# A change to a kernel

A Trainium2 kernel in Tile for eight cores. Each change is traced through the code before it is run; then its result is given, and at the end why.

## The reference

~~~python
import numpy as np
import jax
import jax.numpy as jnp
def _softmax(x, axis=-1):
    return jax.nn.softmax(x, axis=axis)
def _gelu(x):
    return jax.nn.gelu(x, approximate=True)
def _silu(x):
    return jax.nn.silu(x)
def _sigmoid(x):
    return jax.nn.sigmoid(x)
def _layernorm(x, axis=-1, eps=1e-5):
    m = jnp.mean(x, axis=axis, keepdims=True)
    v = jnp.var(x, axis=axis, keepdims=True)
    return (x - m) / jnp.sqrt(v + eps)
def _scatter_add(tgt, idx, src, axis=0):
    return tgt.at[idx].add(src)
def _segment_sum(src, seg, n):
    return jax.ops.segment_sum(src, seg, n)
kernel_name = 'mk_adj_preln_d2_adj_128_77babb'
def setup_float32(seed: int = 0):
    np.random.seed(seed)
    _w = jnp.asarray
    def _rec_inputs():
        import jax
        import jax.numpy as jnp
        _gk = jax.random.key(0)
        x = 7.22e-05 + 1 * jax.random.normal(jax.random.fold_in(_gk, 1), (8, 2048, 128), jnp.float32)
        _a = jax.random.bernoulli(jax.random.fold_in(_gk, 2), 0.0078125, (2048, 2048))
        _a = jnp.logical_or(_a, jnp.swapaxes(_a, -1, -2))
        _a = jnp.logical_or(_a, jnp.eye(2048, dtype=bool))
        _af = _a.astype(jnp.float32)
        _af = _af * jax.random.uniform(jax.random.fold_in(_gk, 3), (2048, 2048), jnp.float32, 0.05, 0.000976562)
        adj = _af
        return x, adj
    x, adj = _rec_inputs()
    def _L0_gnn_setup():
        import jax, jax.numpy as jnp
        import numpy as np
        B, N, F_IN, F_OUT, ORDERS = (32, 2048, 128, 128, 2)
        NUM_MATRICES = 2 * ORDERS + 1
        def _cheb_hops(x0, A, orders):
            hops = []
            x1 = jnp.einsum('bnf,nw->bwf', x0, A)
            hops.append(x1)
            xk_1, xk_2 = (x1, x0)
            for _ in range(2, orders + 1):
                x2 = 2.0 * jnp.einsum('bnf,nw->bwf', xk_1, A) - xk_2
                hops.append(x2)
                xk_1, xk_2 = (x2, xk_1)
            return hops
        key = jax.random.key(0)
        k1, k2, k3, k4, k5 = jax.random.split(key, 5)
        X = jax.random.normal(k1, (B, N, F_IN), dtype=jnp.float32)
        A1 = jax.random.uniform(k2, (N, N), dtype=jnp.float32) * (2.0 / N)
        A2 = jax.random.uniform(k3, (N, N), dtype=jnp.float32) * (2.0 / N)
        stdv = 1.0 / np.sqrt(F_OUT)
        Theta1 = jax.random.uniform(k4, (F_IN * NUM_MATRICES, F_OUT), dtype=jnp.float32, minval=-stdv, maxval=stdv)
        bias = jax.random.uniform(k5, (F_OUT,), dtype=jnp.float32, minval=-stdv, maxval=stdv)
        return {'X': X, 'A1': A1, 'A2': A2, 'Theta1': Theta1, 'bias': bias}
    _L0_gnn_all = _L0_gnn_setup()
    _L0_gnn_in = {k: v for k, v in _L0_gnn_all.items() if k in ('Theta1', 'bias', )}
    del _L0_gnn_all
    def _L1_gnn_setup():
        import jax, jax.numpy as jnp
        import numpy as np
        B, N, F_IN, F_OUT = (4, 4096, 128, 128)
        NEG_SLOPE = 0.2
        EDGE_PROB = 0.05
        key = jax.random.key(0)
        kx, ka, kw, ks, kd = jax.random.split(key, 5)
        x = jax.random.normal(kx, (B, N, F_IN), dtype=jnp.float32)
        a = (jax.random.uniform(ka, (N, N)) < EDGE_PROB).astype(jnp.float32)
        a = a.at[jnp.arange(N), jnp.arange(N)].set(1.0)
        bw = float(np.sqrt(6.0 / (F_IN + F_OUT)))
        w = jax.random.uniform(kw, (F_IN, F_OUT), minval=-bw, maxval=bw, dtype=jnp.float32)
        ba = float(np.sqrt(6.0 / (1 + F_OUT)))
        a_src = jax.random.uniform(ks, (F_OUT,), minval=-ba, maxval=ba, dtype=jnp.float32)
        a_dst = jax.random.uniform(kd, (F_OUT,), minval=-ba, maxval=ba, dtype=jnp.float32)
        return {'x': x, 'a': a, 'w': w, 'a_src': a_src, 'a_dst': a_dst}
    _L1_gnn_all = _L1_gnn_setup()
    _L1_gnn_in = {k: v for k, v in _L1_gnn_all.items() if k in ('w', 'a_src', 'a_dst', )}
    del _L1_gnn_all
    return {
        "x": x,
        "adj": adj,
        "L0_gnn_Theta1": _L0_gnn_in["Theta1"],
        "L0_gnn_bias": _L0_gnn_in["bias"],
        "L1_gnn_w": _L1_gnn_in["w"],
        "L1_gnn_a_src": _L1_gnn_in["a_src"],
        "L1_gnn_a_dst": _L1_gnn_in["a_dst"],
    }
def reference_float32(x, adj, L0_gnn_Theta1, L0_gnn_bias, L1_gnn_w, L1_gnn_a_src, L1_gnn_a_dst):
    import jax
    import jax.numpy as jnp
    def _L0_gnn_ref(X, A1, A2, Theta1, bias):
        import jax, jax.numpy as jnp
        import numpy as np
        B, N, F_IN, F_OUT, ORDERS = (32, 2048, 128, 128, 2)
        NUM_MATRICES = 2 * ORDERS + 1
        def _cheb_hops(x0, A, orders):
            hops = []
            x1 = jnp.einsum('bnf,nw->bwf', x0, A)
            hops.append(x1)
            xk_1, xk_2 = (x1, x0)
            for _ in range(2, orders + 1):
                x2 = 2.0 * jnp.einsum('bnf,nw->bwf', xk_1, A) - xk_2
                hops.append(x2)
                xk_1, xk_2 = (x2, xk_1)
            return hops
        xs = [X] + _cheb_hops(X, A1, ORDERS) + _cheb_hops(X, A2, ORDERS)
        x = jnp.stack(xs, axis=2)
        b, n = (X.shape[0], X.shape[1])
        x = x.reshape(b, n, -1)
        out = jax.nn.relu(x @ Theta1 + bias)
        return out
    def _L1_gnn_ref(x, a, w, a_src, a_dst):
        import jax, jax.numpy as jnp
        import numpy as np
        B, N, F_IN, F_OUT = (4, 4096, 128, 128)
        NEG_SLOPE = 0.2
        EDGE_PROB = 0.05
        h = jnp.einsum('bnf,fo->bno', x, w)
        e_src = jnp.einsum('bno,o->bn', h, a_src)
        e_dst = jnp.einsum('bno,o->bn', h, a_dst)
        e = jax.nn.leaky_relu(e_src[:, :, None] + e_dst[:, None, :], negative_slope=NEG_SLOPE)
        mask = (a > 0)[None, :, :]
        e = jnp.where(mask, e, -jnp.inf)
        alpha = jax.nn.softmax(e, axis=-1)
        out = jnp.einsum('bij,bjo->bio', alpha, h)
        return out
    h = jnp.maximum(_layernorm(x, axis=-1), 0.0)
    x = x + _L0_gnn_ref(h, adj, adj, L0_gnn_Theta1, L0_gnn_bias)
    h = jnp.maximum(_layernorm(x, axis=-1), 0.0)
    x = x + _L1_gnn_ref(h, adj, L1_gnn_w, L1_gnn_a_src, L1_gnn_a_dst)
    return x
_drawn_inputs = setup_float32
def setup_float32(seed=0):
    import zlib
    import numpy as np
    out = dict(_drawn_inputs(seed))
    spreads = {}
    factors = {}
    for name, (base, spread) in spreads.items():
        noise = np.random.default_rng([zlib.crc32(name.encode()), seed]).standard_normal(out[name].shape)
        drawn = base * np.exp(spread * noise) if base else spread * noise
        out[name] = jnp.asarray(drawn.astype(out[name].dtype))
    for name, factor in factors.items():
        out[name] = (out[name] * factor).astype(out[name].dtype)
    return out
def setup_inputs():
    return {k: jnp.asarray(v).astype(jnp.bfloat16) for k, v in setup_float32(0).items()}
def reference(**inputs):
    out = reference_float32(**{k: v.astype(jnp.float32) for k, v in inputs.items()})
    return jax.tree.map(lambda v: v.astype(jnp.bfloat16), out)
~~~

## The kernel

This version passes the check below.

~~~python
from concourse import mybir, bass
A = mybir.AluOpType
AF = mybir.ActivationFunctionType
BF = mybir.dt.bfloat16
F32 = mybir.dt.float32
NB = 16
EPS = 1e-5
def input_shard_spec():
    return {"x": (("core_a", "core_b", "hbm"), None, None)}
def kernel(tc, ins, outs):
    nc = tc.nc
    x, adj = ins["x"], ins["adj"]
    out = outs[0]
    def rows(ap):
        return ap.rearrange("(c p t) f -> p c t f", c=4, t=4)
    with tc.sbuf_pool(name="sb", bufs=1) as sb, tc.sbuf_pool(name="wk", bufs=3) as wk, \
            tc.psum_pool(name="pp", bufs=2) as pp:
        xs = sb.tile([128, NB, 128], BF, name="xs")
        pa_cm = tc.sbuf_pool(name="pa", bufs=1)
        pa = pa_cm.__enter__()
        a = pa.tile([128, NB, 2048], BF, name="a")
        for c in range(4):
            nc.sync.dma_start(out=xs[:, 4 * c:4 * c + 4, :], in_=rows(x[0])[:, c])
        av = rows(adj)
        for k in range(NB):
            nc.sync.dma_start(out=a[:, k, :], in_=av[:, k // 4, k % 4])
        th = sb.tile([128, 5, 128], BF, name="th")
        nc.scalar.dma_start(out=th[:], in_=ins["L0_gnn_Theta1"].rearrange("(m f) o -> f m o", m=5))
        wext = sb.tile([128, 129], BF, name="wext")
        nc.scalar.dma_start(out=wext[:, 0:128], in_=ins["L1_gnn_w"][:, :])
        bias = sb.tile([1, 128], BF, name="bias")
        nc.scalar.dma_start(out=bias[:], in_=ins["L0_gnn_bias"].rearrange("(a f) -> a f", a=1))
        asd = sb.tile([128, 2, 128], BF, name="asd")
        nc.scalar.dma_start(out=asd[:, 0, :], in_=ins["L1_gnn_a_src"].rearrange("(a f) -> a f", a=1).to_broadcast([128, 128]))
        nc.scalar.dma_start(out=asd[:, 1, :], in_=ins["L1_gnn_a_dst"].rearrange("(a f) -> a f", a=1).to_broadcast([128, 128]))
        idn = sb.tile([128, 128], BF, name="idn")
        nc.gpsimd.memset(idn[:], 0.0)
        nc.gpsimd.affine_select(out=idn[:], in_=idn[:], pattern=[[-1, 128]], compare_op=A.not_equal,
                                fill=1.0, base=0, channel_multiplier=1)
        ones = sb.tile([1, 128], BF, name="ones")
        nc.gpsimd.memset(ones[:], 1.0)
        zer = sb.tile([1, 258], BF, name="zer")
        nc.gpsimd.memset(zer[:], 0.0)
        mhalf = sb.tile([128, 4], F32, name="mhalf")
        nc.gpsimd.memset(mhalf[:], -0.5)
        t24 = wk.tile([128, 128], F32, name="t24")
        nc.vector.tensor_tensor(t24[:], th[:, 2, :], th[:, 4, :], A.add)
        thA = sb.tile([128, 128], BF, name="thA")
        nc.vector.tensor_tensor(thA[:], th[:, 0, :], t24[:], A.subtract)
        thB = sb.tile([128, 128], BF, name="thB")
        nc.vector.tensor_tensor(thB[:], th[:, 1, :], th[:, 3, :], A.add)
        thC = sb.tile([128, 128], BF, name="thC")
        nc.vector.tensor_scalar(thC[:], t24[:], 2.0, None, A.mult)
        wa = sb.tile([128, 2], F32, name="wa")
        for q in range(2):
            tmp = wk.tile([128, 128], F32, name="wtmp")
            nc.vector.tensor_tensor(tmp[:], wext[:, 0:128], asd[:, q, :], A.mult)
            nc.vector.reduce_sum(wa[:, q:q + 1], tmp[:], axis=mybir.AxisListType.X)
        nc.vector.tensor_copy(wext[:, 128:129], wa[:, 1:2])
        wsb = sb.tile([128, 128], BF, name="wsb")
        nc.vector.memset(wsb[:], 1.0)
        nc.vector.tensor_scalar(wsb[:], wsb[:], wa[:, 0:1], None, A.mult)
        def layernorm(src, dst):
            st = wk.tile([128, 4, 6], F32, name="st")
            mv = wk.tile([128, 4, 2], F32, name="mv")
            for t in range(4):
                nc.vector.bn_stats(st[:, t, :], src[:, t, :])
                nc.vector.bn_aggr(mv[:, t, :], st[:, t, :])
            ve = wk.tile([128, 4], F32, name="ve")
            nc.vector.tensor_scalar(ve[:], mv[:, :, 1], EPS, None, A.add)
            rs = wk.tile([128, 4], F32, name="rs")
            nc.gpsimd.tensor_tensor(rs[:], ve[:], mhalf[:], A.pow)
            tmp = wk.tile([128, 4, 128], BF, name="lnt")
            for t in range(4):
                nc.vector.tensor_scalar(tmp[:, t, :], src[:, t, :], mv[:, t, 0:1], rs[:, t:t + 1], A.subtract, A.mult)
            nc.vector.tensor_scalar(dst, tmp[:], 0.0, None, A.max)
        h0 = sb.tile([128, NB, 128], BF, name="h0")
        h0T = sb.tile([128, NB, 128], BF, name="h0T")
        for c in range(4):
            layernorm(xs[:, 4 * c:4 * c + 4, :], h0[:, 4 * c:4 * c + 4, :])
        mT = sb.tile([128, NB, 2048], BF, name="mT")
        wv = [a[:, k, :].rearrange("p (c q t) -> p c t q", c=4, t=4) for k in range(NB)]
        p1T = sb.tile([128, 2048], BF, name="p1T")
        p1v = p1T[:].rearrange("p (c q t) -> p c t q", c=4, t=4)
        with tc.psum_pool(name="p1", bufs=1) as p1:
            acc = [p1.tile([128, 512], F32, name=f"acc{q}") for q in range(4)]
            for k in range(NB):
                for q in range(4):
                    nc.tensor.matmul(acc[q][:], lhsT=h0[:, k, :], rhs=a[:, k, 512 * q:512 * q + 512],
                                     start=(k == 0), stop=(k == NB - 1))
                for hf in range(2):
                    pt = pp.tile([128, 8, 128], BF, name="pt")
                    for j in range(8):
                        jb = 8 * hf + j
                        nc.tensor.transpose(pt[:, j, :], wv[k][:, jb // 4, jb % 4, :], idn[:])
                    dst = mT[:, 8 * hf:8 * hf + 8, 128 * k:128 * k + 128]
                    nc.vector.tensor_scalar(dst, pt[:], 0.0, None, A.is_gt)
                if k % 8 == 7:
                    pt = pp.tile([128, 8, 128], BF, name="pt")
                    for j in range(8):
                        nc.tensor.transpose(pt[:, j, :], h0[:, k - 7 + j, :], idn[:])
                    nc.scalar.copy(h0T[:, k - 7:k + 1, :], pt[:])
            for q in range(4):
                (nc.vector.tensor_copy if q % 2 == 0 else nc.scalar.copy)(p1T[:, 512 * q:512 * q + 512], acc[q][:])
        Z = sb.tile([128, NB, 128], BF, name="Z")
        for c in range(4):
            pz = pp.tile([128, 4, 128], F32, name="pz")
            for t in range(4):
                nc.tensor.matmul(pz[:, t, :], lhsT=h0T[:, 4 * c + t, :], rhs=thB[:], start=True, stop=False)
                nc.tensor.matmul(pz[:, t, :], lhsT=p1v[:, c, t, :], rhs=thC[:], start=False, stop=True)
            (nc.vector.tensor_copy if c % 2 == 0 else nc.scalar.copy)(Z[:, 4 * c:4 * c + 4, :], pz[:])
        x1 = sb.tile([128, NB, 128], F32, name="x1")
        hh = sb.tile([128, NB, 129], BF, name="hh")
        dq = sb.tile([128, NB], F32, name="dq")
        dv = sb.tile([128, NB], F32, name="dv")
        r = sb.tile([128, 2048], BF, name="r")
        h2T = sb.tile([128, NB, 128], BF, name="h2T")
        for c in range(4):
            pz = pp.tile([128, 4, 128], F32, name="pz")
            for t in range(4):
                for k in range(NB):
                    nc.tensor.matmul(pz[:, t, :], lhsT=wv[k][:, c, t, :], rhs=Z[:, k, :], start=(k == 0), stop=False)
                nc.tensor.matmul(pz[:, t, :], lhsT=h0T[:, 4 * c + t, :], rhs=thA[:], start=False, stop=False)
                nc.tensor.matmul(pz[:, t, :], lhsT=ones[:], rhs=bias[:], start=False, stop=True)
            blk = slice(4 * c, 4 * c + 4)
            nc.vector.scalar_tensor_tensor(x1[:, blk, :], pz[:], 0.0, xs[:, blk, :], A.max, A.add)
            h2 = wk.tile([128, 4, 128], BF, name="h2")
            layernorm(x1[:, blk, :], h2[:])
            pt = pp.tile([128, 8, 128], BF, name="pt")
            for t in range(4):
                nc.tensor.transpose(pt[:, t, :], h2[:, t, :], idn[:])
            nc.scalar.copy(h2T[:, blk, :], pt[:, 0:4, :])
            ps = pp.tile([128, 4, 128], F32, name="pz")
            nc.tensor.matmul(ps[:].rearrange("p a b -> p (a b)"), lhsT=wsb[:], rhs=h2T[:, blk, :], start=True, stop=True)
            nc.scalar.activation(r[:, 512 * c:512 * c + 512], ps[:].rearrange("p a b -> p (a b)"), AF.Exp, scale=0.8)
            for hf in range(2):
                ph = pp.tile([128, 2, 129], F32, name="pz")
                for t in range(2):
                    nc.tensor.matmul(ph[:, t, :], lhsT=h2T[:, 4 * c + 2 * hf + t, :], rhs=wext[:], start=True, stop=True)
                b0 = 4 * c + 2 * hf
                nc.scalar.activation(dq[:, b0:b0 + 2], ph[:, :, 128], AF.Exp, scale=0.8)
                nc.scalar.activation(dv[:, b0:b0 + 2], ph[:, :, 128], AF.Exp, scale=0.2)
                for t in range(2):
                    nc.vector.tensor_scalar(hh[:, b0 + t, 0:128], ph[:, t, 0:128], dv[:, b0 + t:b0 + t + 1], None, A.mult)
                nc.gpsimd.tensor_copy(hh[:, b0:b0 + 2, 128], dv[:, b0:b0 + 2])
        for s in range(4):
            tiles = [(jc, s) for jc in range(s)] + [(s, ic) for ic in range(s)] + [(s, s)]
            for jc, ic in tiles:
                tt = wk.tile([128, 4, 512], BF, name="tt", bufs=4)
                for t in range(4):
                    jb = 4 * jc + t
                    nc.vector.tensor_scalar(tt[:, t, :], r[:, 512 * ic:512 * ic + 512], dq[:, jb:jb + 1], 1.0, A.mult, A.max)
                m = mT[:, 4 * jc:4 * jc + 4, 512 * ic:512 * ic + 512]
                nc.vector.tensor_tensor(m, m, tt[:], A.mult)
        pa_cm.__exit__(None, None, None)
        pe_cm = tc.sbuf_pool(name="pe", bufs=1)
        pe = pe_cm.__enter__()
        evs = [pe.tile([128, 8, 512], BF, name=f"ev{c}") for c in range(4)]
        ov = out[:, :, :].rearrange("r (c p t) f -> p r c (t f)", c=4, t=4)
        with tc.psum_pool(name="p2", bufs=2) as p2, \
                tc.collective(replica_groups=[list(range(8))], shared_outs=[e[:] for e in evs], sems=4) as cc:
            for ic in range(4):
                pg = [p2.tile([128, 2, 129], F32, name=f"pg{h}") for h in range(2)]
                for h in range(2):
                    nc.tensor.matmul(pg[h][:].rearrange("p a b -> p (a b)"), lhsT=zer[:, 0:128], rhs=zer[:],
                                     start=True, stop=False, skip_group_check=True)
                for jb in range(NB):
                    for t in range(4):
                        i0 = 512 * ic + 128 * t
                        nc.tensor.matmul(pg[t // 2][:, t % 2, :], lhsT=mT[:, jb, i0:i0 + 128], rhs=hh[:, jb, :],
                                         start=False, stop=(jb == NB - 1), skip_group_check=True)
                res = wk.tile([128, 4, 128], BF, name="res")
                for h in range(2):
                    rc = wk.tile([128, 2], F32, name="rc")
                    nc.vector.reciprocal(rc[:], pg[h][:, :, 128])
                    for t in range(2):
                        b = 4 * ic + 2 * h + t
                        nc.vector.scalar_tensor_tensor(res[:, 2 * h + t, :], pg[h][:, t, 0:128], rc[:, t:t + 1], x1[:, b, :], A.mult, A.add)
                inc = cc.remote_dma_broadcast_einops(evs[ic][:], res[:].rearrange("p a b -> p (a b)"),
                                                     remote_sem=cc.sems[ic], repeat="R p f -> S p R f")
                cc.wait_inc(cc.sems[ic], inc, acquire=[evs[ic][:]])
                nc.sync.dma_start(out=ov[:, :, ic, :], in_=evs[ic][:])
        pe_cm.__exit__(None, None, None)
~~~

## The check

Each version is built for the chip and then run in the instruction-level simulator with its race detector on. The run must end, and the outputs must be finite and agree with the reference within bounds. A version can fail by a data race, a semaphore race, a deadlock, NaN or inf, wrong values, a read of memory that it has not written, or a refusal by the build. The simulator fills memory that was never written with NaN and refuses most reads of bytes that still belong to an earlier tile. Tile gives a tile its slot at its first write; tiles of one tag take their slots in the order in which the code first writes them, while other ready work may be reordered; a deadlock over slots is found when the kernel is built.

## Change 1, to the kernel above

~~~diff
--- before.py
+++ after.py
@@ -1,38 +1,60 @@
-from concourse import mybir, bass
+from concourse import mybir, bass, libnrt
 A = mybir.AluOpType
 AF = mybir.ActivationFunctionType
 BF = mybir.dt.bfloat16
 F32 = mybir.dt.float32
 NB = 16
 EPS = 1e-5
+POOL_TT = {(1, 1), (1, 2), (2, 2), (0, 3), (2, 3)}
 def input_shard_spec():
     return {"x": (("core_a", "core_b", "hbm"), None, None)}
+def route(arm, dst_rank):
+    lg = arm.logical - arm.logical % 8 + dst_rank
+    lg %= libnrt.TRN2_NUM_CORES_PER_NODE
+    pd = libnrt.logical_to_physical_core_id(lg, arm.node_id_4, trn_type="TRN2")
+    ps = arm.pa.phys
+    pa = libnrt.PhysicalAddress.from_phys(pd)
+    assert pd // 8 == ps // 8
+    return pa, libnrt.get_dma_mask_from_physical(ps, pd)
+def arrivals(arm, dst_rank):
+    n = 0
+    base = arm.logical - arm.logical % 8
+    pd = libnrt.logical_to_physical_core_id((base + dst_rank) % 128, arm.node_id_4, trn_type="TRN2")
+    for r in range(8):
+        ps = libnrt.logical_to_physical_core_id((base + r) % 128, arm.node_id_4, trn_type="TRN2")
+        n += libnrt.get_dma_mask_from_physical(ps, pd).bit_count()
+    return n
 def kernel(tc, ins, outs):
     nc = tc.nc
     x, adj = ins["x"], ins["adj"]
     out = outs[0]
+    pid = nc.partition_id()
     def rows(ap):
         return ap.rearrange("(c p t) f -> p c t f", c=4, t=4)
+    evd = nc.dram_tensor("evd", [4, 8, 128, 512], BF)
+    groups = [list(range(8))]
     with tc.sbuf_pool(name="sb", bufs=1) as sb, tc.sbuf_pool(name="wk", bufs=3) as wk, \
             tc.psum_pool(name="pp", bufs=2) as pp:
         xs = sb.tile([128, NB, 128], BF, name="xs")
-        pa_cm = tc.sbuf_pool(name="pa", bufs=1)
-        pa = pa_cm.__enter__()
-        a = pa.tile([128, NB, 2048], BF, name="a")
+        a = [sb.tile([128, 2048], BF, name=f"a{k}") for k in range(NB)]
+        th = sb.tile([128, 5, 128], BF, name="th")
+        wext = sb.tile([128, 129], BF, name="wext")
+        bias = sb.tile([1, 128], BF, name="bias")
+        asd = sb.tile([128, 2, 128], BF, name="asd")
         for c in range(4):
             nc.sync.dma_start(out=xs[:, 4 * c:4 * c + 4, :], in_=rows(x[0])[:, c])
         av = rows(adj)
         for k in range(NB):
-            nc.sync.dma_start(out=a[:, k, :], in_=av[:, k // 4, k % 4])
-        th = sb.tile([128, 5, 128], BF, name="th")
-        nc.scalar.dma_start(out=th[:], in_=ins["L0_gnn_Theta1"].rearrange("(m f) o -> f m o", m=5))
-        wext = sb.tile([128, 129], BF, name="wext")
-        nc.scalar.dma_start(out=wext[:, 0:128], in_=ins["L1_gnn_w"][:, :])
-        bias = sb.tile([1, 128], BF, name="bias")
-        nc.scalar.dma_start(out=bias[:], in_=ins["L0_gnn_bias"].rearrange("(a f) -> a f", a=1))
-        asd = sb.tile([128, 2, 128], BF, name="asd")
-        nc.scalar.dma_start(out=asd[:, 0, :], in_=ins["L1_gnn_a_src"].rearrange("(a f) -> a f", a=1).to_broadcast([128, 128]))
-        nc.scalar.dma_start(out=asd[:, 1, :], in_=ins["L1_gnn_a_dst"].rearrange("(a f) -> a f", a=1).to_broadcast([128, 128]))
+            nc.sync.dma_start(out=a[k][:], in_=av[:, k // 4, k % 4])
+            if k == 2:
+                nc.sync.dma_start(out=th[:], in_=ins["L0_gnn_Theta1"].rearrange("(m f) o -> f m o", m=5))
+                nc.sync.dma_start(out=wext[:, 0:128], in_=ins["L1_gnn_w"][:, :])
+                nc.sync.dma_start(out=bias[:], in_=ins["L0_gnn_bias"].rearrange("(a f) -> a f", a=1))
+                nc.sync.dma_start(out=asd[:, 0, :], in_=ins["L1_gnn_a_src"].rearrange("(a f) -> a f", a=1).to_broadcast([128, 128]))
+                nc.sync.dma_start(out=asd[:, 1, :], in_=ins["L1_gnn_a_dst"].rearrange("(a f) -> a f", a=1).to_broadcast([128, 128]))
+        own = sb.tile([128, 2048], BF, name="own")
+        nc.sync.dma_start(out=own[:], in_=adj.rearrange("(s t) w -> s t w", t=4)[bass.ds((pid // 4 + 2) * 128, 128), bass.ds(pid % 4, 1), :]
+                          .rearrange("s a w -> s (a w)"))
         idn = sb.tile([128, 128], BF, name="idn")
         nc.gpsimd.memset(idn[:], 0.0)
         nc.gpsimd.affine_select(out=idn[:], in_=idn[:], pattern=[[-1, 128]], compare_op=A.not_equal,
@@ -41,8 +63,26 @@
         nc.gpsimd.memset(ones[:], 1.0)
         zer = sb.tile([1, 258], BF, name="zer")
         nc.gpsimd.memset(zer[:], 0.0)
-        mhalf = sb.tile([128, 4], F32, name="mhalf")
-        nc.gpsimd.memset(mhalf[:], -0.5)
+        epst = sb.tile([128, 1], F32, name="epst")
+        nc.gpsimd.memset(epst[:], EPS)
+        def layernorm(src, dst):
+            st = wk.tile([128, 4, 6], F32, name="st")
+            mv = wk.tile([128, 4, 2], F32, name="mv")
+            for t in range(4):
+                nc.vector.bn_stats(st[:, t, :], src[:, t, :])
+                nc.vector.bn_aggr(mv[:, t, :], st[:, t, :])
+            rs = wk.tile([128, 4], F32, name="rs")
+            nc.scalar.activation(rs[:], mv[:, :, 1], AF.Ln, bias=epst[:])
+            nc.scalar.activation(rs[:], rs[:], AF.Exp, scale=-0.5)
+            nm = wk.tile([128, 4], F32, name="nm")
+            nc.vector.scalar_tensor_tensor(nm[:], mv[:, :, 0], -1.0, rs[:], A.mult, A.mult)
+            for t in range(4):
+                nc.scalar.activation(dst[:, t, :], src[:, t, :], AF.Relu, bias=nm[:, t:t + 1], scale=rs[:, t:t + 1])
+        nc.scalar.preload_act_table_set("natural_log_exp_and_others")
+        h0 = [sb.tile([128, 4, 128], BF, name=f"h0_{c}") for c in range(4)]
+        h0T = [sb.tile([128, 8, 128], BF, name=f"h0T_{c}") for c in range(2)]
+        for c in range(4):
+            layernorm(xs[:, 4 * c:4 * c + 4, :], h0[c][:])
         t24 = wk.tile([128, 128], F32, name="t24")
         nc.vector.tensor_tensor(t24[:], th[:, 2, :], th[:, 4, :], A.add)
         thA = sb.tile([128, 128], BF, name="thA")
@@ -60,124 +100,167 @@
         wsb = sb.tile([128, 128], BF, name="wsb")
         nc.vector.memset(wsb[:], 1.0)
         nc.vector.tensor_scalar(wsb[:], wsb[:], wa[:, 0:1], None, A.mult)
-        def layernorm(src, dst):
-            st = wk.tile([128, 4, 6], F32, name="st")
-            mv = wk.tile([128, 4, 2], F32, name="mv")
-            for t in range(4):
-                nc.vector.bn_stats(st[:, t, :], src[:, t, :])
-                nc.vector.bn_aggr(mv[:, t, :], st[:, t, :])
-            ve = wk.tile([128, 4], F32, name="ve")
-            nc.vector.tensor_scalar(ve[:], mv[:, :, 1], EPS, None, A.add)
-            rs = wk.tile([128, 4], F32, name="rs")
-            nc.gpsimd.tensor_tensor(rs[:], ve[:], mhalf[:], A.pow)
-            tmp = wk.tile([128, 4, 128], BF, name="lnt")
-            for t in range(4):
-                nc.vector.tensor_scalar(tmp[:, t, :], src[:, t, :], mv[:, t, 0:1], rs[:, t:t + 1], A.subtract, A.mult)
-            nc.vector.tensor_scalar(dst, tmp[:], 0.0, None, A.max)
-        h0 = sb.tile([128, NB, 128], BF, name="h0")
-        h0T = sb.tile([128, NB, 128], BF, name="h0T")
-        for c in range(4):
-            layernorm(xs[:, 4 * c:4 * c + 4, :], h0[:, 4 * c:4 * c + 4, :])
-        mT = sb.tile([128, NB, 2048], BF, name="mT")
-        wv = [a[:, k, :].rearrange("p (c q t) -> p c t q", c=4, t=4) for k in range(NB)]
-        p1T = sb.tile([128, 2048], BF, name="p1T")
-        p1v = p1T[:].rearrange("p (c q t) -> p c t q", c=4, t=4)
+        mA = [[sb.tile([128, 4, 512], BF, name=f"mA{jc}{ic}") for ic in range(2)] for jc in range(4)]
+        mB = [sb.tile([128, 8, 512], BF, name=f"mB{jc}") for jc in range(4)]
+        wv = [a[k][:].rearrange("p (c q t) -> p c t q", c=4, t=4) for k in range(NB)]
+        wo = own[:].rearrange("p (c q t) -> p c t q", c=4, t=4)
+        p1T = [sb.tile([128, 512], BF, name=f"p1T{c}") for c in range(4)]
+        p1v = [p1T[c][:].rearrange("p (q t) -> p t q", t=4) for c in range(4)]
         with tc.psum_pool(name="p1", bufs=1) as p1:
             acc = [p1.tile([128, 512], F32, name=f"acc{q}") for q in range(4)]
             for k in range(NB):
                 for q in range(4):
-                    nc.tensor.matmul(acc[q][:], lhsT=h0[:, k, :], rhs=a[:, k, 512 * q:512 * q + 512],
+                    nc.tensor.matmul(acc[q][:], lhsT=h0[k // 4][:, k % 4, :], rhs=a[k][:, 512 * q:512 * q + 512],
                                      start=(k == 0), stop=(k == NB - 1))
-                for hf in range(2):
+                if k < 8 and k % 2 == 1:
+                    for jc in range(4):
+                        pt = pp.tile([128, 4, 256], BF, name="pt")
+                        for t in range(4):
+                            for kk in range(2):
+                                nc.tensor.transpose(pt[:, t, 128 * kk:128 * kk + 128], wv[k - 1 + kk][:, jc, t, :], idn[:])
+                        i0 = 128 * ((k - 1) % 4)
+                        nc.vector.tensor_scalar(mA[jc][k // 4][:, :, i0:i0 + 256], pt[:], 0.0, None, A.is_gt)
+                if k in (9, 11):
+                    h = (k - 9) // 2
                     pt = pp.tile([128, 8, 128], BF, name="pt")
                     for j in range(8):
-                        jb = 8 * hf + j
-                        nc.tensor.transpose(pt[:, j, :], wv[k][:, jb // 4, jb % 4, :], idn[:])
-                    dst = mT[:, 8 * hf:8 * hf + 8, 128 * k:128 * k + 128]
-                    nc.vector.tensor_scalar(dst, pt[:], 0.0, None, A.is_gt)
-                if k % 8 == 7:
-                    pt = pp.tile([128, 8, 128], BF, name="pt")
-                    for j in range(8):
-                        nc.tensor.transpose(pt[:, j, :], h0[:, k - 7 + j, :], idn[:])
-                    nc.scalar.copy(h0T[:, k - 7:k + 1, :], pt[:])
+                        nc.tensor.transpose(pt[:, j, :], h0[2 * h + j // 4][:, j % 4, :], idn[:])
+                    nc.scalar.copy(h0T[h][:], pt[:])
             for q in range(4):
-                (nc.vector.tensor_copy if q % 2 == 0 else nc.scalar.copy)(p1T[:, 512 * q:512 * q + 512], acc[q][:])
-        Z = sb.tile([128, NB, 128], BF, name="Z")
+                (nc.vector.tensor_copy if q % 2 == 0 else nc.scalar.copy)(p1T[q][:], acc[q][:])
+        cc_cm = tc.collective(replica_groups=groups, shared_outs=[m[:] for m in mB] + [evd[:, :, :, :]], sems=8)
+        cc = cc_cm.__enter__()
+        mo = [sb.tile([128, 512], BF, name=f"mo{jc}") for jc in range(4)]
+        for h in range(2):
+            pt = pp.tile([128, 8, 128], BF, name="pt")
+            for j in range(8):
+                nc.tensor.transpose(pt[:, j, :], wo[:, 2 * h + j // 4, j % 4, :], idn[:])
+            for g in range(2):
+                nc.vector.tensor_scalar(mo[2 * h + g][:].rearrange("p (a b) -> p a b", a=4), pt[:, 4 * g:4 * g + 4, :], 0.0, None, A.is_gt)
+        Z = [sb.tile([128, 4, 128], BF, name=f"Z{c}") for c in range(4)]
         for c in range(4):
             pz = pp.tile([128, 4, 128], F32, name="pz")
             for t in range(4):
-                nc.tensor.matmul(pz[:, t, :], lhsT=h0T[:, 4 * c + t, :], rhs=thB[:], start=True, stop=False)
-                nc.tensor.matmul(pz[:, t, :], lhsT=p1v[:, c, t, :], rhs=thC[:], start=False, stop=True)
-            (nc.vector.tensor_copy if c % 2 == 0 else nc.scalar.copy)(Z[:, 4 * c:4 * c + 4, :], pz[:])
-        x1 = sb.tile([128, NB, 128], F32, name="x1")
-        hh = sb.tile([128, NB, 129], BF, name="hh")
-        dq = sb.tile([128, NB], F32, name="dq")
-        dv = sb.tile([128, NB], F32, name="dv")
-        r = sb.tile([128, 2048], BF, name="r")
-        h2T = sb.tile([128, NB, 128], BF, name="h2T")
-        for c in range(4):
+                nc.tensor.matmul(pz[:, t, :], lhsT=h0T[c // 2][:, 4 * (c % 2) + t, :], rhs=thB[:], start=True, stop=False)
+                nc.tensor.matmul(pz[:, t, :], lhsT=p1v[c][:, t, :], rhs=thC[:], start=False, stop=True)
+            (nc.vector.tensor_copy if c % 2 == 0 else nc.scalar.copy)(Z[c][:], pz[:])
+        for jc in range(4):
+            inc = cc.remote_dma_broadcast_einops(mB[jc][:], mo[jc][:], remote_sem=cc.sems[jc], repeat="R p f -> S p R f")
+            cc.wait_inc(cc.sems[jc], inc, acquire=[mB[jc][:]])
+        x1 = [sb.tile([128, 4, 128], F32, name=f"x1_{c}") for c in range(4)]
+        hh = [sb.tile([128, 4, 129], BF, name=f"hh{c}") for c in range(4)]
+        dq = [sb.tile([128, 4], F32, name=f"dq{c}") for c in range(4)]
+        dv = [sb.tile([128, 4], F32, name=f"dv{c}") for c in range(4)]
+        r = sb.tile([128, 4, 512], BF, name="r")
+        h2T = [sb.tile([128, 4, 128], BF, name=f"h2T{c}") for c in range(4)]
+        def hop2(c):
             pz = pp.tile([128, 4, 128], F32, name="pz")
             for t in range(4):
                 for k in range(NB):
-                    nc.tensor.matmul(pz[:, t, :], lhsT=wv[k][:, c, t, :], rhs=Z[:, k, :], start=(k == 0), stop=False)
-                nc.tensor.matmul(pz[:, t, :], lhsT=h0T[:, 4 * c + t, :], rhs=thA[:], start=False, stop=False)
+                    nc.tensor.matmul(pz[:, t, :], lhsT=wv[k][:, c, t, :], rhs=Z[k // 4][:, k % 4, :], start=(k == 0), stop=False)
+                nc.tensor.matmul(pz[:, t, :], lhsT=h0T[c // 2][:, 4 * (c % 2) + t, :], rhs=thA[:], start=False, stop=False)
                 nc.tensor.matmul(pz[:, t, :], lhsT=ones[:], rhs=bias[:], start=False, stop=True)
-            blk = slice(4 * c, 4 * c + 4)
-            nc.vector.scalar_tensor_tensor(x1[:, blk, :], pz[:], 0.0, xs[:, blk, :], A.max, A.add)
+            return pz
+        def post(c, pz):
+            nc.vector.scalar_tensor_tensor(x1[c][:], pz[:], 0.0, xs[:, 4 * c:4 * c + 4, :], A.max, A.add)
             h2 = wk.tile([128, 4, 128], BF, name="h2")
-            layernorm(x1[:, blk, :], h2[:])
+            layernorm(x1[c], h2)
             pt = pp.tile([128, 8, 128], BF, name="pt")
             for t in range(4):
                 nc.tensor.transpose(pt[:, t, :], h2[:, t, :], idn[:])
-            nc.scalar.copy(h2T[:, blk, :], pt[:, 0:4, :])
-            ps = pp.tile([128, 4, 128], F32, name="pz")
-            nc.tensor.matmul(ps[:].rearrange("p a b -> p (a b)"), lhsT=wsb[:], rhs=h2T[:, blk, :], start=True, stop=True)
-            nc.scalar.activation(r[:, 512 * c:512 * c + 512], ps[:].rearrange("p a b -> p (a b)"), AF.Exp, scale=0.8)
+            nc.scalar.copy(h2T[c][:], pt[:, 0:4, :])
+            ps = pp.tile([128, 512], F32, name="ps", tag="pt")
+            nc.tensor.matmul(ps[:], lhsT=wsb[:], rhs=h2T[c][:].rearrange("p a b -> p (a b)"), start=True, stop=True)
+            nc.scalar.activation(r[:, c, :], ps[:], AF.Exp, scale=0.8)
             for hf in range(2):
-                ph = pp.tile([128, 2, 129], F32, name="pz")
+                ph = pp.tile([128, 2, 129], F32, name="ps", tag="pt")
                 for t in range(2):
-                    nc.tensor.matmul(ph[:, t, :], lhsT=h2T[:, 4 * c + 2 * hf + t, :], rhs=wext[:], start=True, stop=True)
-                b0 = 4 * c + 2 * hf
-                nc.scalar.activation(dq[:, b0:b0 + 2], ph[:, :, 128], AF.Exp, scale=0.8)
-                nc.scalar.activation(dv[:, b0:b0 + 2], ph[:, :, 128], AF.Exp, scale=0.2)
+                    nc.tensor.matmul(ph[:, t, :], lhsT=h2T[c][:, 2 * hf + t, :], rhs=wext[:], start=True, stop=True)
+                b0 = 2 * hf
+                nc.scalar.activation(dq[c][:, b0:b0 + 2], ph[:, :, 128], AF.Exp, scale=0.8)
+                nc.scalar.activation(dv[c][:, b0:b0 + 2], ph[:, :, 128], AF.Exp, scale=0.2)
                 for t in range(2):
-                    nc.vector.tensor_scalar(hh[:, b0 + t, 0:128], ph[:, t, 0:128], dv[:, b0 + t:b0 + t + 1], None, A.mult)
-                nc.gpsimd.tensor_copy(hh[:, b0:b0 + 2, 128], dv[:, b0:b0 + 2])
-        for s in range(4):
-            tiles = [(jc, s) for jc in range(s)] + [(s, ic) for ic in range(s)] + [(s, s)]
-            for jc, ic in tiles:
+                    nc.scalar.activation(hh[c][:, b0 + t, 0:128], ph[:, t, 0:128], AF.Copy, scale=dv[c][:, b0 + t:b0 + t + 1])
+                nc.vector.tensor_copy(hh[c][:, b0:b0 + 2, 128], dv[c][:, b0:b0 + 2])
+        def T(jc, ic):
+            if ic < 2:
+                m = mA[jc][ic][:]
                 tt = wk.tile([128, 4, 512], BF, name="tt", bufs=4)
                 for t in range(4):
-                    jb = 4 * jc + t
-                    nc.vector.tensor_scalar(tt[:, t, :], r[:, 512 * ic:512 * ic + 512], dq[:, jb:jb + 1], 1.0, A.mult, A.max)
-                m = mT[:, 4 * jc:4 * jc + 4, 512 * ic:512 * ic + 512]
-                nc.vector.tensor_tensor(m, m, tt[:], A.mult)
-        pa_cm.__exit__(None, None, None)
-        pe_cm = tc.sbuf_pool(name="pe", bufs=1)
-        pe = pe_cm.__enter__()
-        evs = [pe.tile([128, 8, 512], BF, name=f"ev{c}") for c in range(4)]
-        ov = out[:, :, :].rearrange("r (c p t) f -> p r c (t f)", c=4, t=4)
-        with tc.psum_pool(name="p2", bufs=2) as p2, \
-                tc.collective(replica_groups=[list(range(8))], shared_outs=[e[:] for e in evs], sems=4) as cc:
-            for ic in range(4):
-                pg = [p2.tile([128, 2, 129], F32, name=f"pg{h}") for h in range(2)]
+                    nc.vector.tensor_scalar(tt[:, t, :], r[:, ic, :], dq[jc][:, t:t + 1], 1.0, A.mult, A.max)
+            else:
+                m = mB[jc][:, 4 * (ic - 2):4 * (ic - 2) + 4, :]
+                tt = wk.tile([128, 4, 512], BF, name="tt", bufs=4)
+                tv = tt[:].rearrange("p i (j b) -> p i j b", j=4)
+                for t in range(4):
+                    nc.vector.tensor_scalar(tv[:, :, t, :], r[:, ic, :].rearrange("p (i b) -> p i b", i=4),
+                                            dq[jc][:, t:t + 1], 1.0, A.mult, A.max)
+            (nc.gpsimd if (jc, ic) in POOL_TT else nc.vector).tensor_tensor(m, m, tt[:], A.mult)
+        def P(jc, jb, ic, ib):
+            if ic < 2:
+                return mA[jc][ic][:, jb, 128 * ib:128 * ib + 128]
+            return mB[jc][:, 4 * (ic - 2) + ib, 128 * jb:128 * jb + 128]
+        pg = {}
+        def gat(ic, jcs, p2):
+            if ic not in pg:
+                pg[ic] = [p2.tile([128, 2, 129], F32, name=f"pg{ic}_{h}", tag=f"pg{ic % 2}_{h}") for h in range(2)]
                 for h in range(2):
-                    nc.tensor.matmul(pg[h][:].rearrange("p a b -> p (a b)"), lhsT=zer[:, 0:128], rhs=zer[:],
+                    nc.tensor.matmul(pg[ic][h][:].rearrange("p a b -> p (a b)"), lhsT=zer[:, 0:128], rhs=zer[:],
                                      start=True, stop=False, skip_group_check=True)
-                for jb in range(NB):
+            for jc in jcs:
+                for jb in range(4):
                     for t in range(4):
-                        i0 = 512 * ic + 128 * t
-                        nc.tensor.matmul(pg[t // 2][:, t % 2, :], lhsT=mT[:, jb, i0:i0 + 128], rhs=hh[:, jb, :],
-                                         start=False, stop=(jb == NB - 1), skip_group_check=True)
-                res = wk.tile([128, 4, 128], BF, name="res")
-                for h in range(2):
-                    rc = wk.tile([128, 2], F32, name="rc")
-                    nc.vector.reciprocal(rc[:], pg[h][:, :, 128])
-                    for t in range(2):
-                        b = 4 * ic + 2 * h + t
-                        nc.vector.scalar_tensor_tensor(res[:, 2 * h + t, :], pg[h][:, t, 0:128], rc[:, t:t + 1], x1[:, b, :], A.mult, A.add)
-                inc = cc.remote_dma_broadcast_einops(evs[ic][:], res[:].rearrange("p a b -> p (a b)"),
-                                                     remote_sem=cc.sems[ic], repeat="R p f -> S p R f")
-                cc.wait_inc(cc.sems[ic], inc, acquire=[evs[ic][:]])
-                nc.sync.dma_start(out=ov[:, :, ic, :], in_=evs[ic][:])
-        pe_cm.__exit__(None, None, None)
+                        nc.tensor.matmul(pg[ic][t // 2][:, t % 2, :], lhsT=P(jc, jb, ic, t), rhs=hh[jc][:, jb, :],
+                                         start=False, stop=(jc == 3 and jb == 3), skip_group_check=True)
+        res = {}
+        def fin(ic):
+            res[ic] = wk.tile([128, 4, 128], BF, name="res", bufs=4)
+            for h in range(2):
+                rc = wk.tile([128, 2], F32, name="rc")
+                nc.vector.reciprocal(rc[:], pg[ic][h][:, :, 128])
+                for t in range(2):
+                    nc.vector.scalar_tensor_tensor(res[ic][:, 2 * h + t, :], pg[ic][h][:, t, 0:128], rc[:, t:t + 1],
+                                                   x1[ic][:, 2 * h + t, :], A.mult, A.add)
+        ov = out[:, :, :].rearrange("r (c p t) f -> c r p (t f)", c=4, t=4)
+        def send(ics):
+            for arm in tc.SwitchCoreId([mybir.EngineType.Pool], n=256):
+                pa, mask = route(arm, 0)
+                for ic in ics:
+                    cc.remote_dma(evd[ic, arm.logical % 8], res[ic][:].rearrange("p a b -> p (a b)"),
+                                  remote_sem=cc.sems[4 + ic], pid=pa.pnc, routing_id=pa.rid, dma_engine_mask=mask)
+                if arm.logical % 8 == 0:
+                    for ic in ics:
+                        cc.wait_inc(cc.sems[4 + ic], arrivals(arm, 0), acquire=[evd[ic]])
+            for ic in ics:
+                nc.sync.dma_start(out=ov[ic], in_=evd[ic], cond=pid == 0)
+        with tc.psum_pool(name="p2", bufs=1) as p2:
+            z0 = hop2(0)
+            z1 = hop2(1)
+            post(0, z0)
+            z2 = hop2(2)
+            post(1, z1)
+            T(0, 0)
+            z3 = hop2(3)
+            post(2, z2)
+            for jc, ic in [(1, 0), (1, 1), (0, 1)]:
+                T(jc, ic)
+            post(3, z3)
+            for jc, ic in [(2, 0), (2, 1), (1, 2), (0, 2), (2, 2)]:
+                T(jc, ic)
+            gat(0, [0, 1, 2], p2)
+            for jc, ic in [(3, 0), (3, 1), (3, 2)]:
+                T(jc, ic)
+            gat(1, [0, 1, 2], p2)
+            gat(0, [3], p2)
+            fin(0)
+            for jc, ic in [(0, 3), (1, 3), (2, 3), (3, 3)]:
+                T(jc, ic)
+            gat(1, [3], p2)
+            fin(1)
+            gat(2, [0, 1, 2, 3], p2)
+            fin(2)
+            gat(3, [0, 1, 2, 3], p2)
+            fin(3)
+            send([0, 1])
+            send([2, 3])
+        cc_cm.__exit__(None, None, None)
~~~

### Trace

1. Hunks in diff order.
 - Imports `libnrt`; adds `POOL_TT`, `route`, `arrivals`, `pid`, and the DRAM buffer `evd` [4,8,128,512].
 - `a` becomes 16 tiles in `sb`; the weight loads move to the sync queue; `own` loads one adj row block chosen by `pid`.
 - `mhalf` is replaced by `epst`; layernorm uses Ln, Exp and Relu on ScalarE, with new tag `nm`.
 - `mT` splits into `mA` (rows 0-7, local) and `mB` (rows 8-15, gathered through `mo`, sems 0-3).
 - `Z`, `x1`, `hh`, `dq`, `dv`, `h2T` become per-block tiles; `ps`/`ph` move to tag `pt`.
 - hop2/post/T/gat/fin are interleaved; `p2` has bufs=1 and four tags.
 - The output gather goes to rank 0 in `evd`, sems 4-7, with the store under `cond=pid == 0`.

2. Does SBUF still fit, with `pa` gone and `a` kept in `sb`? Bytes per partition.
 - Inputs: `xs` 4096, `a` 65536, th/wext/bias/asd 2306, `own` 4096, idn/ones/zer/epst 1032. Sum 77066.
 - `h0`+`h0T` 8192, thA/B/C + wa + wsb 1032: 86290. `mA` 32768, `mB` 32768: 151826.
 - `p1T`, `mo`, `Z` 4096 each: 164114. `x1` 8192, `hh` 4128, dq+dv 128, `r` 4096, `h2T` 4096: 184754.
 - `wk`: t24 1536, wtmp 1536, st 288, mv 96, rs 48, nm 48, h2 3072, tt 16384, res 4096, rc 24 = 27128. Total 211882.
 - Rounding each slot to 32 bytes adds wext 30, zer 28, epst 28, wa 24, hh 96, dq/dv 128, rs 48, nm 48, rc 72 = 502, giving 212384. The Trainium skill's SBUF page gives about 208 KiB usable. It fits with about 450 bytes left; anything hidden of that size would break it, but none is printed.

3. PSUM: `pp` has `pt` and `pz` at two slots of 2 KiB, so 4 banks. `p1` uses 4 and closes before `p2` opens; `p2` with `pg0_0`, `pg0_1`, `pg1_0`, `pg1_1` uses 4. Eight in all. `ps` is 512 F32 = 2048 bytes and `pt` [4,256] BF = 2048 bytes, one bank each.

4. Can the `pz` slots deadlock? z0 and z1 hold both; `post(0, z0)` reads z0 before `hop2(2)` is written; `post(1, z1)` precedes `hop2(3)`. Each post's `pt`, `ps`, `ph`, `ph` are read in turn. `gat(2,...)` takes tag `pg0_*` after `fin(0)`, and `gat(3,...)` takes `pg1_*` after `fin(1)`. No circular wait appears.

5. Accumulation flags: `gat` starts each bank with a zero matmul over all 258 columns, `start=True`, and the rest use `start=False`. The Trainium skill's PSUM page says start clears only bits in its bank and quadrants, then sets bits on the columns written, so splitting `gat(0,[0,1,2])` and `gat(0,[3])` keeps the sums; another ic is in another bank. In hop2 group t finishes before t+1 starts.

6. Is `mA` indexed right? k=1: blocks 0,1 go to columns 0..255 of `mA[jc][0]`; k=3: `i0=128*(2%4)=256`; k=5: `mA[jc][1]`, i0=0; k=7: 256. All 512 columns of both are written. `P` reads `[:, jb, 128*ib:...]`, which matches.

7. Is `own` the right block? `rows` maps row = 512c+4p+t. Block 8+pid has c=2+pid//4, t=pid%4. The load takes s from (pid//4+2)*128 and t=pid%4: pid 0 gives block 8, pid 5 gives c=3,t=1, block 13, pid 7 block 15. `mo[2h+g]` takes pt[:,4g:4g+4], which is jc=2h+g, laid out (j,i). The broadcast puts sender R at `mB[jc][:,R,:]`, read as `4*(ic-2)+ib`; R=5 is ic=3, ib=1, block 13. `tv` writes [p,i,t,b] with r as (i,b), the same order.

8. Who writes `mB` before T? Each `remote_dma_broadcast_einops` is followed by `wait_inc(... acquire=[mB[jc][:]])`, one semaphore per jc. `mB` sits in `sb` with no earlier tenant. T overwrites it locally only after that acquire, when all eight senders have arrived, so no late remote write is left.

9. `h0T[0]` is filled at k=9 and `h0T[1]` at k=11, from `h0[2h+j//4]`; both precede Z. `th` and `wext` are loaded before t24 and the wa product.

10. T order: (0,0); then (1,0),(1,1),(0,1); (2,0),(2,1),(1,2),(0,2),(2,2); (3,0),(3,1),(3,2); (0..3,3). Sixteen distinct tiles, each after post(jc) and post(ic). `gat(0,[0,1,2])` needs (0..2,0), done; `gat(1,[3])` needs (3,1), done; gats 2 and 3 follow all their tiles. `tt` has four slots, released by the product on Pool or Vector.

11. Operands: the Pool products read `mA`/`mB` and `tt`, all SBUF; GpSimd touches no PSUM. ScalarE reads `ph` from PSUM with a [128,1] scale. Ln(var+eps), then Exp at -0.5, is the inverse square root; Relu(x*rs + nm) with nm = -mean*rs is the old normalisation. The ScalarE page names a set holding both exp and ln. Exp's error of up to 165 ULP vanishes in bf16.

12. Output: `res` has four slots, all live until the sends. Each rank writes `evd[ic, rank]` on rank 0, sems 4..7, one per ic. Rank 0 waits for `arrivals`, the sum of popcounts of the same masks that `route` passes, and acquires `evd[ic]` before the sync DMA. Is one increment posted per mask bit? The deciding line is inside `cc.remote_dma` and is left out; the count at least uses the same function on both ends.

13. Does storing only on rank 0 leave output missing? `ov[ic]` covers r, p, t and f for c=ic, so all of `out` is written by rank 0. Which core's `out` is compared is not printed. Other ranks neither read `evd` nor store, so they read no unwritten bytes.

14. Weighing: no fault is established. The open risks are the space margin of about 450 bytes, the arrival count and the rank-0-only store. The riskiest new access is the store's read of `evd[ic]`; it is closed by `cc.wait_inc(cc.sems[4 + ic], arrivals(arm, 0), acquire=[evd[ic]])`. The forecast is a pass.

Verdict before the run: it passes the check (chance of passing: 69 in 100).

### Result

The version passed the check.

## Why change 1 passed

A near version produced NaN or inf:

~~~text
concourse.bass_interp.WorkerFailure: Worker process crashed during simulation: 2 (exit code 1), 3 (exit code 1), 4 (exit code 1), 5 (exit code 1), 6 (exit code 1), 7 (exit code 1), 8 (exit code 1)
Worker 2 raised bass_rust.NonfiniteError: evd has 524288 nan elements, 100%
(The other workers' errors are in this exception's `raised`, and on stderr.)
~~~

From that version to this one:

~~~diff
--- before.py
+++ after.py
@@ -233,5 +233,5 @@
                         cc.wait_inc(cc.sems[4 + ic], arrivals(arm, 0), acquire=[evd[ic]])
             for ic in ics:
-                nc.sync.dma_start(out=ov[ic], in_=evd[ic])
+                nc.sync.dma_start(out=ov[ic], in_=evd[ic], cond=pid == 0)
         with tc.psum_pool(name="p2", bufs=1) as p2:
             z0 = hop2(0)
~~~

The easiest place to break is the store out of `evd`. The writes `cc.remote_dma(evd[ic, arm.logical % 8], ...)` all use `route(arm, 0)`, so only rank 0's `evd` is ever filled; on the other seven cores it keeps the NaN with which the simulator fills unwritten memory.

The line that keeps it right is `nc.sync.dma_start(out=ov[ic], in_=evd[ic], cond=pid == 0)`. The near version lacked only `cond=pid == 0`, so every core read its own `evd`. Its message fits: "evd has 524288 nan elements, 100%" is 8 x 128 x 512, exactly one `evd[ic]` slice, wholly unwritten, and the crashed workers are 2 to 8, seven of eight. The remaining one is likely rank 0.

On rank 0 the order comes from `cc.wait_inc(cc.sems[4 + ic], arrivals(arm, 0), acquire=[evd[ic]])`. `wait_inc` itself holds no engine; it makes this core's later accesses to the acquired buffer wait for the announced count. The store stands after the join of the arms, so it waits for the largest count announced in any arm, which is rank 0's.

The deciding rule, that the simulator fills memory that was never written with NaN, comes from the stated check and the message.

On a chip. No chip run of this version is shown, and a pass in the simulator leaves that open.

The trace in hindsight. The forecast was right. Step 13 decided it: other ranks "neither read `evd` nor store", which is what `cond=pid == 0` secures and the near version shows broken. The recounted sums of step 2 (212384 of about 212,800 bytes) stand, as do the eight PSUM banks of step 3. Step 14 credits too much to one line: it says that the store's read of `evd[ic]` is closed by `cc.wait_inc`, but the near version has that same line and its store still read NaN. The wait orders the read on rank 0 only in the sense that the data has arrived there; on the other seven ranks it is `cond=pid == 0` that closes it. Step 5's "another ic is in another bank" is too wide: it holds for ic 0 and 1, which are open together, but by `tag=f"pg{ic % 2}_{h}"` ic 2 and 3 reuse their banks, after `fin(0)` and `fin(1)`, so the sums are still safe. Step 12 left the increment per mask bit open and step 13 left open which core's `out` is compared; both rested on lines not printed, and the pass settles both for the simulator only. The pass also settles for the build that the pools fit in the narrow space margin.

To carry over. When an all-to-all gather becomes a send to one rank, check that every later read of the receive buffer is restricted to that rank, and that the same read follows the acquire of the arrival count.
